# A change to a kernel

A Trainium2 kernel in Tile for eight cores. Each change is traced through the code before it is run; then its result is given, and at the end why.

## The inputs

From the reference program:

~~~python
kernel_name = 'mk_seq_postln_d1_jaxref_r8_536120'
~~~

The reference program's inputs, by name, type and shape, before any split over the cores:

~~~text
L0_attn_x: bfloat16 [1, 1024, 256]
L0_attn_w_aq: bfloat16 [16, 256, 128]
L0_attn_w_ak: bfloat16 [16, 256, 128]
L0_attn_w_av: bfloat16 [16, 256, 128]
L0_attn_w_ao: bfloat16 [16, 128, 256]
L0_ffn_router_w: bfloat16 [16, 256]
L0_ffn_router_bias: bfloat16 [16]
L0_ffn_Wu: bfloat16 [16, 256, 128]
L0_ffn_Wg: bfloat16 [16, 256, 128]
L0_ffn_Wd: bfloat16 [16, 128, 256]
L0_ffn_Su: bfloat16 [1, 256, 256]
L0_ffn_Sg: bfloat16 [1, 256, 256]
L0_ffn_Sd: bfloat16 [1, 256, 256]
~~~

## The kernel

This version passes the check below.

~~~python
import numpy as np
import ml_dtypes
from concourse import mybir
import concourse.bass as bass
BF = mybir.dt.bfloat16
F32 = mybir.dt.float32
F32R = mybir.dt.float32r
AF = mybir.ActivationFunctionType
ALU = mybir.AluOpType
T, M, D, NE = 1024, 256, 128, 16
CORES = ("core_a", "core_b", "hbm")
def input_shard_spec():
    return {
        "L0_attn_w_aq": (CORES, None, None),
        "L0_attn_w_ak": (CORES, None, None),
        "L0_attn_w_av": (CORES, None, None),
    }
def _consts():
    pos = np.arange(T, dtype=np.float32)
    dims = np.arange(D // 2, dtype=np.float32)
    freq = np.power(np.float32(1250.0), -dims / np.float32(D // 2)).astype(np.float32)
    rad = (pos[:, None] * freq[None, :]).astype(np.float32)
    cos = np.cos(rad).T
    sin = np.sin(rad).T
    cs = np.stack([sin, cos], 1).reshape(64, 2, 4, 256).transpose(0, 2, 1, 3).reshape(64, 4 * 512)
    ident = np.eye(128, dtype=np.float32)
    j = np.arange(128)[:, None]
    i = np.arange(128)[None, :]
    mask = np.where(i < j, -1e30, 0.0)
    cs = np.concatenate([cs, cs], 0)
    return np.ascontiguousarray(cs.astype(np.float32)), np.concatenate([ident, mask], 1).astype(ml_dtypes.bfloat16), ident
def kernel(tc, ins, outs):
    nc = tc.nc
    out = outs[0]
    x = ins["L0_attn_x"]
    cs_np, im_np, id_np = _consts()
    cs_d = nc.inline_tensor(cs_np, name="rope_cs")
    im_d = nc.inline_tensor(im_np, name="ident_mask")
    id_d = nc.inline_tensor(id_np, name="ident_f")
    groups = [list(range(8))]
    with (
        tc.sbuf_pool(name="sb", bufs=1) as sb,
        tc.sbuf_pool(name="wk", bufs=2) as wk,
        tc.psum_pool(name="pb", bufs=6) as pb,
        tc.psum_pool(name="po", bufs=2) as po,
    ):
        xs = sb.tile([128, 8, M], BF, name="xs")
        imt = sb.tile([128, 256], BF, name="imt")
        idf = sb.tile([128, 128], F32, name="idf")
        wq = sb.tile([128, 2, 2, 128], BF, name="wq")
        wk_ = sb.tile([128, 2, 2, 128], BF, name="wk_")
        wv = sb.tile([128, 2, 2, 128], BF, name="wv")
        cs = sb.tile([128, 4, 768], F32, name="cs")
        xr = x[0].rearrange("(b p) m -> p b m", p=128)
        def load_cs(eng, u):
            eng.dma_start(out=cs[:, u, 0:512], in_=cs_d[:, u * 512:(u + 1) * 512])
        nc.sync.dma_start(out=xs[:, 0:2], in_=xr[:, 0:2])
        nc.scalar.dma_start(out=imt[:], in_=im_d[:])
        nc.sync.dma_start(out=wk_[:], in_=ins["L0_attn_w_ak"].rearrange("h (p c) d -> p h c d", c=2))
        nc.scalar.dma_start(out=xs[:, 6:8], in_=xr[:, 6:8])
        load_cs(nc.sync, 0)
        nc.scalar.dma_start(out=wq[:], in_=ins["L0_attn_w_aq"].rearrange("h (p c) d -> p h c d", c=2))
        load_cs(nc.sync, 3)
        nc.sync.dma_start(out=xs[:, 2:6], in_=xr[:, 2:6])
        load_cs(nc.sync, 1)
        load_cs(nc.sync, 2)
        nc.sync.dma_start(out=wv[:], in_=ins["L0_attn_w_av"].rearrange("h (p c) d -> p h c d", c=2))
        nc.sync.dma_start(out=idf[:], in_=id_d[:])
        ident = imt[:, 0:128]
        mask = imt[:, 128:256]
        pid = nc.sync.partition_id()
        xo = sb.tile([64, 2, M], BF, name="xo")
        xh = x[0].rearrange("(g t) m -> t g m", g=2)
        nc.sync.dma_start(out=xo[:], in_=xh[bass.ds(pid * 64, 64)])
        wao = sb.tile([128, 16, M], BF, name="wao")
        nc.sync.dma_start(out=wao[:], in_=ins["L0_attn_w_ao"].rearrange("h d m -> d h m"))
        rwT = sb.tile([NE, M], BF, name="rwT")
        nc.sync.dma_start(out=rwT[:], in_=ins["L0_ffn_router_w"][:, :])
        rb = sb.tile([64, NE], BF, name="rb")
        nc.sync.dma_start(out=rb[:], in_=ins["L0_ffn_router_bias"][:].rearrange("(o e) -> o e", o=1).broadcast_to([64, NE]))
        wu = sb.tile([128, NE, 2, 128], BF, name="wu")
        wg = sb.tile([128, NE, 2, 128], BF, name="wg")
        nc.sync.dma_start(out=wu[:], in_=ins["L0_ffn_Wu"].rearrange("e (p c) f -> p e c f", c=2))
        nc.sync.dma_start(out=wg[:], in_=ins["L0_ffn_Wg"].rearrange("e (p c) f -> p e c f", c=2))
        su_w = sb.tile([128, 2, 256], BF, name="su_w")
        sg_w = sb.tile([128, 2, 256], BF, name="sg_w")
        nc.sync.dma_start(out=su_w[:], in_=ins["L0_ffn_Su"][0].rearrange("(p c) f -> p c f", c=2))
        nc.sync.dma_start(out=sg_w[:], in_=ins["L0_ffn_Sg"][0].rearrange("(p c) f -> p c f", c=2))
        wd = sb.tile([128, NE, M], BF, name="wd")
        nc.sync.dma_start(out=wd[:], in_=ins["L0_ffn_Wd"].rearrange("e f m -> f e m"))
        sd_w = sb.tile([128, 2, M], BF, name="sd_w")
        nc.sync.dma_start(out=sd_w[:], in_=ins["L0_ffn_Sd"][0].rearrange("(b f) m -> f b m", b=2))
        xT = sb.tile([128, 2, T], BF, name="xT")
        rot = {nm: sb.tile([128, 2, 2, T], BF, name="rot_" + nm) for nm in "qk"}
        va = sb.tile([128, 8, 2, 258], F32R, name="va")
        one32 = sb.tile([128, 32], F32, name="one32")
        nc.gpsimd.memset(one32[:], 1.0)
        nc.vector.tensor_copy(va[:, :, :, 256:258], one32[:].rearrange("p (b h o) -> p b h o", b=8, h=2))
        pT = sb.tile([128, 20, 2, 256], F32R, name="pT")
        send = [sb.tile([128, 8, 2, 2, 64], BF, name=f"send{g}") for g in range(2)]
        recv = [sb.tile([128, 8, 2, 2, 64], BF, name=f"recv{g}") for g in range(2)]
        w2 = {}
        def w_relayout(nm, w, engs):
            w_r = sb.tile([128, 2, 2, 2, 64], BF, name="w_r" + nm)
            for half in range(2):
                engs[half](w_r[:, :, half], w[:, :, :, half * 64:(half + 1) * 64].rearrange("p h c d -> p c h d"))
            w2[nm] = w_r
        def a_t(u):
            ts = slice(u * 256, (u + 1) * 256)
            tp = po.tile([128, 2, 256], BF, name="tp", tag="o")
            for cc in range(2):
                for b in range(2):
                    nc.tensor.transpose(tp[:, cc, b * 128:(b + 1) * 128], xs[:, u * 2 + b, cc::2], ident)
            (nc.vector.tensor_copy if u == 0 else nc.scalar.copy)(xT[:, :, ts], tp[:])
        fs = {}
        def a_neg(u):
            nc.scalar.mul(cs[:, u, 512:768], cs[:, u, 0:256], -1.0)
        def a_mm(u, nm):
            ts = slice(u * 256, (u + 1) * 256)
            ps = pb.tile([128, 2, 256], F32, name="ps", tag="big")
            for half in range(2):
                for cc in range(2):
                    nc.tensor.matmul(ps[:, half], lhsT=w2[nm][:, cc, half].rearrange("p h d -> p (h d)"),
                                     rhs=xT[:, cc, ts], start=(cc == 0), stop=(cc == 1))
            fs[u, nm, "ps"] = ps
        def a_m(u, nm):
            ps = fs.pop((u, nm, "ps"))
            m = wk.tile([128, 2, 2, 256], F32, name="m", tag="m", bufs=4)
            nc.vector.tensor_mul(m[:, 1], ps[:], cs[:, u, 0:512].rearrange("p (s t) -> p s t", s=2))
            nc.vector.tensor_mul(m[:, 0], ps[:], cs[:, u, 256:768].rearrange("p (s t) -> p s t", s=2))
            f = wk.tile([128, 2, 256], F32, name="f", tag="f", bufs=3)
            (nc.vector if (u, nm) == (3, "q") else nc.gpsimd).tensor_tensor(out=f[:], in0=m[:, :, 0], in1=m[:, :, 1], op=ALU.add)
            fs[u, nm] = f
        def a_h(u, nm):
            ts = slice(u * 256, (u + 1) * 256)
            nc.scalar.copy(rot[nm][:, 0, :, ts], fs[u, nm][:])
        def a_hl(u, nm):
            a_h(u, nm)
            a_l(u, nm)
        def a_l(u, nm):
            ts = slice(u * 256, (u + 1) * 256)
            f = fs.pop((u, nm))
            eng = nc.vector if (u == 3 or (nm == "k" and u > 0)) else nc.gpsimd
            eng.tensor_tensor(out=rot[nm][:, 1, :, ts], in0=f[:], in1=rot[nm][:, 0, :, ts], op=ALU.subtract)
        def a_v(u):
            ps = po.tile([128, 2, 256], F32, name="vps", tag="o")
            for b in range(2):
                tb = u * 2 + b
                for cc in range(2):
                    nc.tensor.matmul(ps[:, b], lhsT=xT[:, cc, tb * 128:(tb + 1) * 128],
                                     rhs=wv[:, :, cc, :], start=(cc == 0), stop=(cc == 1))
            pv = ps[:].rearrange("p b (h d) -> p b h d", h=2)
            tb = u * 2
            nc.scalar.copy(va[:, tb:tb + 2, :, 0:128], pv)
            fs[u, "v"] = pv
        def a_vl(u):
            tb = u * 2
            pv = fs.pop((u, "v"))
            nc.vector.tensor_sub(va[:, tb:tb + 2, :, 128:256], pv, va[:, tb:tb + 2, :, 0:128])
        def pidx(u, jb):
            return u * (u + 1) + jb
        def s_c(u, jp):
            sp = [pb.tile([128, 2, 256], F32, name=f"sp{h}", tag="big") for h in range(2)]
            diag = jp == u
            for k in range(2):
                jb = 2 * jp + k
                off = max(0, jb - 2 * u) * 128
                js = slice(jb * 128, (jb + 1) * 128)
                isl = slice(u * 256 + off, (u + 1) * 256)
                terms = [(half, kl, ql) for kl, ql in ((0, 0), (1, 0), (0, 1)) for half in range(2)]
                for n, (half, kl, ql) in enumerate(terms):
                    for h in range(2):
                        hp = slice(h * 64, (h + 1) * 64)
                        nc.tensor.matmul(sp[h][:, k, off:256], lhsT=rot["k"][hp, kl, half, js],
                                         rhs=rot["q"][hp, ql, half, isl], start=(n == 0), stop=(n == 5 and not diag))
                if diag:
                    for h in range(2):
                        nc.tensor.matmul(sp[h][:, k, off:off + 128], lhsT=ident, rhs=mask, start=False, stop=True)
            i0 = pidx(u, 2 * jp)
            for h in range(2):
                if not diag:
                    nc.scalar.activation(pT[:, i0:i0 + 2, h], sp[h][:], AF.Exp, scale=1.0 / 128.0)
                else:
                    nc.scalar.activation(pT[:, i0, h], sp[h][:, 0], AF.Exp, scale=1.0 / 128.0)
                    nc.scalar.activation(pT[:, i0 + 1, h, 128:256], sp[h][:, 1, 128:256], AF.Exp, scale=1.0 / 128.0)
        ots, ons = {}, {}
        def o_p(u, n):
            k, h = n // 2, n % 2
            ib = 2 * u + k
            op = pb.tile([128, 258], F32, name="op", tag="big")
            for jb in range(ib + 1):
                nc.tensor.matmul(op[:], lhsT=pT[:, pidx(u, jb), h, k * 128:(k + 1) * 128], rhs=va[:, jb, h, :],
                                 start=(jb == 0), stop=(jb == ib))
            rs = rsa[:, 4 * u + n:4 * u + n + 1]
            nc.vector.reciprocal(rs, op[:, 256:257])
            tl = wk.tile([128, 128], F32, name="tl", tag="tl", bufs=3)
            nc.scalar.activation(tl[:], op[:, 128:256], AF.Copy, scale=rs)
            ons[u, n] = op, rs, tl
        def o_n(u, n):
            op, rs, tl = ons[u, n]
            on = wk.tile([128, 128], F32, name="on", tag="on", bufs=4)
            nc.vector.scalar_tensor_tensor(out=on[:], in0=op[:, 0:128], scalar=rs, in1=tl[:],
                                           op0=ALU.mult, op1=ALU.add)
            ons[u, n] = on
        def o_t(u, n):
            if n == 0:
                ots[u] = po.tile([128, 2, 2, 128], F32, name="ot", tag="o")
            k, h = n // 2, n % 2
            nc.tensor.transpose(ots[u][:, h, k, :], ons.pop((u, n))[:], idf[:])
        def o_e(u):
            ot = ots.pop(u)
            s4 = slice(4 * (u % 2), 4 * (u % 2) + 4)
            hi, lo = (send[u // 2][:, s4, l].rearrange("p s h t -> p h s t") for l in range(2))
            otv = ot[:].rearrange("p h k (s t) -> p h (k s) t", t=64)
            nc.scalar.copy(hi, otv)
            nc.vector.tensor_sub(lo, otv, hi)
        def exchange(g):
            with tc.collective(replica_groups=groups, shared_outs=[recv[g][:]], sems=1) as cc:
                (s0,) = cc.sems
                n = cc.remote_dma_broadcast_einops(recv[g][:].rearrange("p r l h t -> p r (l h t)"),
                                                   send[g][:].rearrange("p s l h t -> p s (l h t)"),
                                                   remote_sem=s0, rearrange="R p S f -> S p R f")
                cc.wait_inc(s0, n, acquire=[recv[g][:]])
        rw = sb.tile([128, 2, NE], F32, name="rw")
        nhalf = sb.tile([64, 1], F32, name="nhalf")
        nc.gpsimd.memset(nhalf[:], -0.5)
        hT = [sb.tile([128, NE + 2, 64], BF, name=f"hT{g}") for g in range(2)]
        every = [sb.tile([64, 8, M + 2], BF, name=f"every{g}") for g in range(2)]
        rsa = sb.tile([128, 16], F32, name="rsa")
        def prep():
            rtp = po.tile([128, 2, NE], BF, name="rtp", tag="o")
            for c in range(2):
                nc.tensor.transpose(rtp[:, c, :], rwT[:, c::2], ident[0:NE, 0:NE])
            nc.vector.tensor_copy(rw[:], rtp[:])
        st = {}
        ones = sb.tile([128, 1], BF, name="ones")
        nc.gpsimd.memset(ones[:], 1.0)
        warm = sb.tile([128, 512], BF, name="warm")
        nc.gpsimd.memset(warm[:], 0.0)
        def spin(n):
            wp = pb.tile([128, 512], F32, name="wp", tag="big")
            for _ in range(n):
                nc.tensor.matmul(wp[:], lhsT=warm[:, 0:128], rhs=warm[:], start=True, stop=True)
        def ln_stats(g, src):
            bs = wk.tile([64, 6], F32, name="bs", tag="bs")
            nc.vector.bn_stats(out=bs[:], in_=src[:].rearrange("p c m -> p (c m)"))
            mv = wk.tile([64, 2], F32, name="mv", tag="mv")
            nc.vector.bn_aggr(out=mv[:], in_=bs[:])
            ve = wk.tile([64, 1], F32, name="ve", tag="ve")
            nc.vector.tensor_scalar(out=ve[:], in0=mv[:, 1:2], scalar1=1e-5, scalar2=None, op0=ALU.add)
            rstd = wk.tile([64, 1], F32, name="rstd", tag="rstd")
            nc.gpsimd.tensor_tensor(out=rstd[:], in0=ve[:], in1=nhalf[:], op=ALU.pow)
            st[g, "mv"], st[g, "rstd"], st[g, "src"] = mv, rstd, src
        def ln_norm(g, dst):
            nc.vector.tensor_scalar(out=dst, in0=st[g, "src"][:], scalar1=st[g, "mv"][:, 0:1], scalar2=st[g, "rstd"][:],
                                    op0=ALU.subtract, op1=ALU.mult)
        def r_mm(g, cc):
            if cc == 0:
                st[g, "rT"] = po.tile([128, 2, 64], F32, name="rT", tag="o")
            rT = st[g, "rT"]
            for c in (cc,):
                nc.tensor.matmul(rT[:, c], lhsT=xo[:, g, c::2], rhs=ident[0:64, 0:64], start=True, stop=False)
                for h in range(16):
                    for l in range(2):
                        nc.tensor.matmul(rT[:, c], lhsT=wao[:, h, c::2], rhs=recv[g][:, h // 2, l, h % 2],
                                         start=False, stop=(l == 1 and h == 15))
            if cc == 1:
                rv = wk.tile([128, 2, 64], F32, name="rv", tag="rv")
                nc.vector.tensor_copy(rv[:], rT[:])
                st[g, "rv"] = rv
        def r_t(g):
            rp = po.tile([64, 2, 128], F32, name="rp", tag="o")
            for c in range(2):
                nc.tensor.transpose(rp[:, c], st[g, "rv"][:, c], idf[:])
            ln_stats(g, rp)
        def x_n(g):
            x1 = wk.tile([64, 2, 128], F32, name="x1", tag="x1")
            ln_norm(g, x1[:])
            st[g, "x1"] = x1
        def x_t(g):
            x1 = st[g, "x1"]
            xp = po.tile([128, 2, 64], F32, name="xp", tag="o")
            for c in range(2):
                nc.tensor.transpose(xp[:, c], x1[:, c], idf[0:64, 0:64])
            x1Tf = wk.tile([128, 2, 64], F32, name="x1Tf", tag="x1Tf", bufs=2)
            nc.vector.tensor_copy(x1Tf[:], xp[:])
            x1T = wk.tile([128, 2, 64], BF, name="x1T", tag="x1T", bufs=2)
            nc.scalar.copy(x1T[:], x1Tf[:])
            st[g, "x1T"], st[g, "x1Tf"] = x1T, x1Tf
        def route(g):
            lg = pb.tile([64, NE], F32, name="lg", tag="big")
            for c in range(2):
                nc.tensor.matmul(lg[:], lhsT=st[g, "x1Tf"][:, c, :], rhs=rw[:, c, :], start=(c == 0), stop=(c == 1))
            lb = wk.tile([64, NE], F32, name="lb", tag="lb")
            nc.vector.tensor_add(lb[:], lg[:], rb[:])
            m8 = wk.tile([64, 8], F32, name="m8", tag="m8")
            nc.vector.max(out=m8[:], in_=lb[:])
            mk = wk.tile([64, NE], F32, name="mk", tag="mk")
            nc.vector.tensor_scalar(out=mk[:], in0=lb[:], scalar1=m8[:, 1:2], scalar2=None, op0=ALU.is_ge)
            ml = wk.tile([64, NE], F32, name="ml", tag="ml")
            ssum = wk.tile([64, 1], F32, name="ssum", tag="ssum")
            nc.vector.scalar_tensor_tensor(out=ml[:], in0=lg[:], scalar=-0.5, in1=mk[:], op0=ALU.mult, op1=ALU.mult, accum_out=ssum[:])
            th = wk.tile([64, NE], F32, name="th", tag="th")
            nc.scalar.activation(th[:], lg[:], AF.Tanh, bias=ssum[:])
            hm = wk.tile([64, NE], F32, name="hm", tag="hm")
            nc.vector.tensor_scalar(out=hm[:], in0=th[:], scalar1=1.0, scalar2=0.5, op0=ALU.add, op1=ALU.mult)
            comb = wk.tile([64, NE], BF, name="comb", tag="comb")
            nc.vector.tensor_mul(comb[:], hm[:], mk[:])
            st[g, "comb"] = comb
        def shared(g):
            x1T = st[g, "x1T"]
            ug = pb.tile([128, 2, 2, 64], F32, name="ug", tag="big")
            for k, w in ((0, su_w), (1, sg_w)):
                for b in range(2):
                    for c in range(2):
                        nc.tensor.matmul(ug[:, k, b], lhsT=w[:, c, b * 128:(b + 1) * 128], rhs=x1T[:, c, :],
                                         start=(c == 0), stop=(c == 1))
            sl = wk.tile([128, 512], BF, name="sl", tag="sl")
            nc.scalar.activation(sl[:, 0:128], ug[:, 0].rearrange("p a b -> p (a b)"), AF.Silu)
            nc.vector.tensor_mul(hT[g][:, NE:NE + 2, :].rearrange("p a b -> p (a b)"), sl[:, 0:128], ug[:, 1].rearrange("p a b -> p (a b)"))
        def up(g, q):
            x1T = st[g, "x1T"]
            for k, w in ((1, wg), (0, wu)):
                ug = pb.tile([128, 512], F32, name="ug", tag="big")
                for e in range(8):
                    for c in range(2):
                        nc.tensor.matmul(ug[:, e * 64:(e + 1) * 64], lhsT=w[:, 8 * q + e, c, :], rhs=x1T[:, c, :],
                                         start=(c == 0), stop=(c == 1))
                st[g, k, q] = ug
        def glu_c(g, q):
            comb = st[g, "comb"]
            cbp = pb.tile([128, 512], F32, name="cbp", tag="big")
            for e in range(8):
                nc.tensor.matmul(cbp[:, e * 64:(e + 1) * 64], lhsT=comb[:, 8 * q + e:8 * q + e + 1].broadcast_to([64, 128]),
                                 rhs=ident[0:64, 0:64], start=True, stop=True)
            cb = wk.tile([128, 512], BF, name="cb", tag="cb")
            nc.scalar.copy(cb[:], cbp[:])
            gc = wk.tile([128, 512], BF, name="gc", tag="gc")
            nc.vector.tensor_mul(gc[:], cb[:], st[g, 1, q][:])
            st[g, "gc", q] = gc
        def glu_s(g, q):
            sl = wk.tile([128, 512], BF, name="sl", tag="sl")
            nc.scalar.activation(sl[:], st[g, 0, q][:], AF.Silu)
            nc.vector.tensor_mul(hT[g][:, 8 * q:8 * q + 8, :].rearrange("p a b -> p (a b)"), st[g, "gc", q][:], sl[:])
        def down(g, part):
            if part == 0:
                st[g, "yT"] = po.tile([128, 2, 64], F32, name="yT", tag="o")
            yT = st[g, "yT"]
            if part < 2:
                items = ([(hT[g][:, NE + b, :], sd_w[:, b]) for b in range(2)] if part == 0 else [])
                items += [(hT[g][:, e, :], wd[:, e]) for e in range(8 * part, 8 * part + 8)]
                for c in range(2):
                    for n, (hh, w) in enumerate(items):
                        nc.tensor.matmul(yT[:, c], lhsT=w[:, c::2], rhs=hh, start=(part == 0 and n == 0 and c == 0),
                                         stop=(part == 1 and n == len(items) - 1 and c == 1))
        def y_t(g):
            yv = wk.tile([128, 2, 64], F32, name="yv", tag="yv")
            nc.vector.tensor_add(yv[:], st[g, "yT"][:], st[g, "x1Tf"][:])
            yp = po.tile([64, 2, 128], F32, name="yp", tag="o")
            for c in range(2):
                nc.tensor.transpose(yp[:, c], yv[:, c], idf[:])
            ln_stats(g, yp)
        def flag():
            le = wk.tile([128, 16], F32, name="le", tag="le")
            nc.vector.tensor_scalar(out=le[:], in0=rsa[:], scalar1=1e25, scalar2=None, op0=ALU.is_le)
            good = wk.tile([128, 1], F32, name="good", tag="good")
            nc.vector.scalar_tensor_tensor(out=le[:], in0=rsa[:], scalar=1e-25, in1=le[:], op0=ALU.is_ge, op1=ALU.mult,
                                           accum_out=good[:])
            bad = wk.tile([128, 1], BF, name="bad", tag="bad")
            nc.vector.tensor_scalar(out=bad[:], in0=good[:], scalar1=-1.0, scalar2=16.0, op0=ALU.mult, op1=ALU.add)
            st["bad"] = bad
        def flag_sum():
            fp = po.tile([64, 1], F32, name="fp", tag="o")
            nc.tensor.matmul(fp[:], lhsT=st["bad"][:].broadcast_to([128, 64]), rhs=ones[:], start=True, stop=True)
            fs_ = sb.tile([64, 2], BF, name="fs_")
            nc.vector.tensor_copy(fs_[:], fp[:].broadcast_to([64, 2]))
            st["fp"] = fs_
        def verdict():
            bi = wk.tile([1, 1], mybir.dt.int32, name="bi", tag="bi")
            nc.vector.reduce_max(out=bi[:], in_=every[1][0:1, :, M], axis=mybir.AxisListType.X)
            return nc.values_load(bi[:], min_val=0, max_val=2048)
        def exact():
            sw = cs[:].rearrange("p u f -> p (u f)")
            for ib in range(8):
                for h in range(2):
                    n = (ib + 1) * 128
                    hp = slice(h * 64, (h + 1) * 64)
                    isl = slice(ib * 128, n)
                    for c0 in range(0, n, 512):
                        w = min(512, n - c0)
                        last = c0 + w == n
                        ps = pb.tile([128, 512], F32, name="xs_ps", tag="big")
                        terms = [(half, kl, ql) for kl, ql in ((0, 0), (1, 0), (0, 1)) for half in range(2)]
                        for i, (half, kl, ql) in enumerate(terms):
                            nc.tensor.matmul(ps[:, 0:w], lhsT=rot["q"][hp, ql, half, isl], rhs=rot["k"][hp, kl, half, c0:c0 + w],
                                             start=(i == 0), stop=(i == 5 and not last))
                        if last:
                            nc.tensor.matmul(ps[:, w - 128:w], lhsT=mask, rhs=ident, start=False, stop=True)
                        nc.vector.tensor_copy(sw[:, c0:c0 + w], ps[:, 0:w])
                    mx = wk.tile([128, 1], F32, name="mx", tag="mx")
                    nc.vector.reduce_max(out=mx[:], in_=sw[:, 0:n], axis=mybir.AxisListType.X)
                    nb = wk.tile([128, 1], F32, name="nb", tag="nb")
                    nc.vector.tensor_scalar(out=nb[:], in0=mx[:], scalar1=-1.0 / 128.0, scalar2=None, op0=ALU.mult)
                    nc.scalar.activation(sw[:, 0:n], sw[:, 0:n], AF.Exp, bias=nb[:], scale=1.0 / 128.0)
                    for jb in range(ib + 1):
                        pp = pb.tile([128, 128], F32, name="pp", tag="big")
                        nc.tensor.transpose(pp[:], sw[:, jb * 128:(jb + 1) * 128], idf[:])
                        nc.vector.tensor_copy(pT[:, pidx(ib // 2, jb), h, (ib % 2) * 128:(ib % 2) * 128 + 128], pp[:])
            for u in (3, 2, 1, 0):
                for n in range(4):
                    o_p(u, n)
                    o_n(u, n)
                    o_t(u, n)
                o_e(u)
            exchange(1)
            exchange(0)
            for g in (1, 0):
                r_mm(g, 0); r_mm(g, 1); r_t(g); x_n(g); x_t(g); route(g); shared(g)
                for q in range(2):
                    up(g, q); glu_c(g, q); glu_s(g, q)
                down(g, 0); down(g, 1); y_t(g); fin(g)
        def fin(g):
            ob = wk.tile([64, M + 2], BF, name="ob", tag="ob")
            ln_norm(g, ob[:, 0:M].rearrange("p (m c) -> p c m", c=2))
            nc.vector.tensor_copy(ob[:, M:M + 2], st["fp"][:])
            with tc.collective(replica_groups=groups, shared_outs=[every[g][:]], sems=1) as cc:
                (s1,) = cc.sems
                n = cc.remote_dma_broadcast_einops(every[g][:], ob[:], remote_sem=s1, repeat="R p f -> S p R f")
                cc.wait_inc(s1, n, acquire=[every[g][:]])
            nc.sync.dma_start(out=out[0, g * 512:(g + 1) * 512].rearrange("(r p) m -> p r m", p=64), in_=every[g][:, :, 0:M])
        with tc.manual_schedule(engines={mybir.EngineType.PE, mybir.EngineType.Activation, mybir.EngineType.DVE, mybir.EngineType.Pool}):
            nc.scalar.preload_act_table(AF.Exp)
            w_relayout("k", wk_, [nc.vector.tensor_copy, nc.gpsimd.tensor_copy]); a_t(0); a_t(3); a_neg(0)
            w_relayout("q", wq, [nc.gpsimd.tensor_copy, nc.vector.tensor_copy]); a_neg(3)
            a_mm(0, "k"); a_mm(3, "q"); a_t(1); a_mm(3, "k")
            a_m(0, "k"); a_m(3, "q"); a_h(0, "k"); a_h(3, "q"); a_l(0, "k"); a_m(3, "k"); a_l(3, "q")
            a_t(2); a_mm(1, "k"); a_neg(1); a_neg(2); a_m(1, "k"); a_hl(3, "k")
            s_c(3, 0)
            a_mm(2, "k"); a_m(2, "k"); a_hl(1, "k"); a_mm(2, "q")
            s_c(3, 3)
            a_mm(1, "q"); a_v(0); a_m(2, "q"); a_hl(2, "k")
            s_c(3, 1)
            a_mm(0, "q"); a_v(1); a_vl(0); a_m(1, "q"); a_hl(2, "q")
            s_c(3, 2)
            a_v(2); a_v(3); a_vl(1); a_m(0, "q"); a_vl(2); a_vl(3); a_hl(1, "q")
            s_c(2, 0)
            a_hl(0, "q")
            pieces = [(u, n) for u in (3, 2, 1, 0) for n in range(4)]
            chunks = {0: (2, 1), 1: (2, 2), 4: (1, 0), 6: (1, 1), 8: (0, 0)}
            for i, p in enumerate(pieces):
                o_p(*p)
                if i in chunks:
                    s_c(*chunks[i])
                if i >= 1:
                    o_n(*pieces[i - 1])
                if i >= 2:
                    o_t(*pieces[i - 2])
                    if pieces[i - 2][1] == 3:
                        o_e(pieces[i - 2][0])
                        if pieces[i - 2][0] == 2:
                            prep()
                            exchange(1)
            o_n(0, 3); o_t(0, 2); o_t(0, 3); o_e(0); flag(); exchange(0)
            nc.scalar.preload_act_table(AF.Silu)
            r_mm(1, 0); r_mm(1, 1); spin(2); r_t(1); flag_sum()
            r_mm(0, 0); r_mm(0, 1); spin(2); x_n(1); x_t(1); r_t(0); route(1); shared(1)
            up(1, 0); x_n(0); glu_c(1, 0); up(1, 1); glu_s(1, 0)
            x_t(0); glu_c(1, 1); route(0); glu_s(1, 1); shared(0); down(1, 0)
            up(0, 0); down(1, 1); y_t(1); glu_c(0, 0); up(0, 1); glu_s(0, 0); fin(1); glu_c(0, 1); glu_s(0, 1); down(0, 0); spin(4); down(0, 1)
            y_t(0); fin(0)
            bad = verdict()
        with tc.If(bad > 0, preferred_fallthrough_block=False):
            exact()
~~~

## The check

Each version is built for the chip and then run in the instruction-level simulator with its race detector on. The run must end, and the outputs must be finite and agree with the reference within bounds. A version can fail by a data race, a semaphore race, a deadlock, NaN or inf, wrong values, a read of memory that it has not written, or a refusal by the build. The simulator fills memory that was never written with NaN and refuses most reads of bytes that still belong to an earlier tile. Tile gives a tile its slot at its first write; tiles of one tag take their slots in the order in which the code first writes them, while other ready work may be reordered; a deadlock over slots is found when the kernel is built. The race detector takes semaphore waits and drains, with what follows from them, as order. Queue order serves between TensorE's matmuls and transposes, except in the row-tile case below; on another engine it does not order a compute instruction's write after an earlier compute instruction's read, whatever the distance. It also counts as data races, when nothing orders them, two engines on one PSUM bank and 32-partition quadrant, reads included; two matmuls from different row tiles of one tiling mode into one bank and quadrant; and two Pool instructions in which different Q7 cores both read or both write the same 16 partitions, the cores being counted from each operand's start partition. A wait on an engine's compute instruction covers its earlier compute instructions. Most reads of SBUF or PSUM bytes last written under another tensor's name are refused, padding included.

## Change 1, to the kernel above

~~~diff
--- before.py
+++ after.py
@@ -214,6 +214,37 @@
             otv = ot[:].rearrange("p h k (s t) -> p h (k s) t", t=64)
             nc.scalar.copy(hi, otv)
             nc.vector.tensor_sub(lo, otv, hi)
+        rst, oTs, on2 = {}, {}, {}
+        def q_s(u):
+            sm = pb.tile([128, 2, 256], F32, name="sm", tag="big")
+            jbs = range(2 * u + 2)
+            for h in range(2):
+                for jb in jbs:
+                    off = max(0, jb - 2 * u) * 128
+                    nc.tensor.matmul(sm[:, h, off:256], lhsT=ones_r[:], rhs=pT[:, pidx(u, jb), h, off:256],
+                                     start=(h == 0 and jb == 0), stop=(h == 1 and jb == jbs[-1]))
+            rs = wk.tile([128, 2, 256], F32, name="rs2", tag="rs2")
+            nc.vector.reciprocal(rs[:], sm[:])
+            nc.sync.dma_start(out=rs_d[u:u + 1, :], in_=rs[0:1].rearrange("o h t -> o (h t)"))
+            nc.sync.dma_start(out=rsa[:, 4 * u:4 * u + 4], in_=rs_d[u, :].rearrange("(p c) -> p c", p=128))
+            rst[u] = rs
+        def q_v(u, h):
+            oT = po.tile([128, 256], F32, name="oT", tag="o")
+            jbs = range(2 * u + 2)
+            for jb in jbs:
+                off = max(0, jb - 2 * u) * 128
+                for l in range(2):
+                    nc.tensor.matmul(oT[:, off:256], lhsT=va[:, jb, h, l * 128:(l + 1) * 128], rhs=pT[:, pidx(u, jb), h, off:256],
+                                     start=(jb == 0 and l == 0), stop=(jb == jbs[-1] and l == 1))
+            oTs[u, h] = oT
+        def q_n(u, h):
+            on = wk.tile([128, 4, 64], F32, name="on2", tag="on2", bufs=3)
+            nc.vector.tensor_mul(on[:].rearrange("p s t -> p (s t)"), oTs.pop((u, h))[:], rst[u][:, h])
+            nc.scalar.copy(send[0][:, 4 * u:4 * u + 4, 0, h], on[:])
+            on2[u, h] = on
+        def q_e(u, h):
+            s4 = slice(4 * u, 4 * u + 4)
+            nc.vector.tensor_sub(send[0][:, s4, 1, h], on2.pop((u, h))[:], send[0][:, s4, 0, h])
         def exchange(g):
             with tc.collective(replica_groups=groups, shared_outs=[recv[g][:]], sems=1) as cc:
                 (s0,) = cc.sems
@@ -233,6 +264,11 @@
                 nc.tensor.transpose(rtp[:, c, :], rwT[:, c::2], ident[0:NE, 0:NE])
             nc.vector.tensor_copy(rw[:], rtp[:])
         st = {}
+        ones_f = sb.tile([128, 128], F32, name="ones_f")
+        nc.gpsimd.memset(ones_f[:], 1.0)
+        ones_r = sb.tile([128, 128], F32R, name="ones_r")
+        nc.gpsimd.tensor_copy(ones_r[:], ones_f[:])
+        rs_d = nc.dram_tensor("rs_d", (2, 512), F32)
         ones = sb.tile([128, 1], BF, name="ones")
         nc.gpsimd.memset(ones[:], 1.0)
         warm = sb.tile([128, 512], BF, name="warm")
@@ -370,7 +406,7 @@
             nc.vector.tensor_scalar(out=bad[:], in0=good[:], scalar1=-1.0, scalar2=16.0, op0=ALU.mult, op1=ALU.add)
             st["bad"] = bad
         def flag_sum():
-            fp = po.tile([64, 1], F32, name="fp", tag="o")
+            fp = pb.tile([64, 1], F32, name="fp", tag="big")
             nc.tensor.matmul(fp[:], lhsT=st["bad"][:].broadcast_to([128, 64]), rhs=ones[:], start=True, stop=True)
             fs_ = sb.tile([64, 2], BF, name="fs_")
             nc.vector.tensor_copy(fs_[:], fp[:].broadcast_to([64, 2]))
@@ -406,12 +442,18 @@
                         pp = pb.tile([128, 128], F32, name="pp", tag="big")
                         nc.tensor.transpose(pp[:], sw[:, jb * 128:(jb + 1) * 128], idf[:])
                         nc.vector.tensor_copy(pT[:, pidx(ib // 2, jb), h, (ib % 2) * 128:(ib % 2) * 128 + 128], pp[:])
-            for u in (3, 2, 1, 0):
+            for u in (3, 2):
                 for n in range(4):
                     o_p(u, n)
                     o_n(u, n)
                     o_t(u, n)
                 o_e(u)
+            for u in (1, 0):
+                q_s(u)
+                for h in range(2):
+                    q_v(u, h)
+                    q_n(u, h)
+                    q_e(u, h)
             exchange(1)
             exchange(0)
             for g in (1, 0):
@@ -445,8 +487,8 @@
             a_v(2); a_v(3); a_vl(1); a_m(0, "q"); a_vl(2); a_vl(3); a_hl(1, "q")
             s_c(2, 0)
             a_hl(0, "q")
-            pieces = [(u, n) for u in (3, 2, 1, 0) for n in range(4)]
-            chunks = {0: (2, 1), 1: (2, 2), 4: (1, 0), 6: (1, 1), 8: (0, 0)}
+            pieces = [(u, n) for u in (3, 2) for n in range(4)]
+            chunks = {0: (2, 1), 1: (2, 2), 3: (1, 0), 4: (1, 1), 5: (0, 0)}
             for i, p in enumerate(pieces):
                 o_p(*p)
                 if i in chunks:
@@ -457,16 +499,15 @@
                     o_t(*pieces[i - 2])
                     if pieces[i - 2][1] == 3:
                         o_e(pieces[i - 2][0])
-                        if pieces[i - 2][0] == 2:
-                            prep()
-                            exchange(1)
-            o_n(0, 3); o_t(0, 2); o_t(0, 3); o_e(0); flag(); exchange(0)
+            q_s(1); o_n(2, 3); o_t(2, 2); q_v(1, 0); o_t(2, 3); o_e(2); exchange(1)
+            q_v(1, 1); q_n(1, 0); q_s(0); q_n(1, 1); q_e(1, 0); q_v(0, 0); q_e(1, 1); q_v(0, 1)
+            q_n(0, 0); q_n(0, 1); q_e(0, 0); q_e(0, 1); exchange(0)
             nc.scalar.preload_act_table(AF.Silu)
-            r_mm(1, 0); r_mm(1, 1); spin(2); r_t(1); flag_sum()
-            r_mm(0, 0); r_mm(0, 1); spin(2); x_n(1); x_t(1); r_t(0); route(1); shared(1)
-            up(1, 0); x_n(0); glu_c(1, 0); up(1, 1); glu_s(1, 0)
-            x_t(0); glu_c(1, 1); route(0); glu_s(1, 1); shared(0); down(1, 0)
-            up(0, 0); down(1, 1); y_t(1); glu_c(0, 0); up(0, 1); glu_s(0, 0); fin(1); glu_c(0, 1); glu_s(0, 1); down(0, 0); spin(4); down(0, 1)
+            prep()
+            r_mm(1, 0); r_mm(1, 1); r_t(1); flag(); flag_sum()
+            r_mm(0, 0); x_n(1); r_mm(0, 1); x_t(1); r_t(0); route(1); shared(1); up(1, 0); x_n(0); x_t(0)
+            glu_c(1, 0); glu_s(1, 0); up(1, 1); route(0); shared(0); up(0, 0); glu_c(1, 1); glu_s(1, 1); down(1, 0)
+            glu_c(0, 0); glu_s(0, 0); up(0, 1); down(1, 1); y_t(1); glu_c(0, 1); glu_s(0, 1); fin(1); down(0, 0); down(0, 1)
             y_t(0); fin(0)
             bad = verdict()
         with tc.If(bad > 0, preferred_fallthrough_block=False):
~~~

### Trace

1. The hunks, in order.
   - New q_s/q_v/q_n/q_e: one "big" PSUM tile `sm`, "o" PSUM tiles `oT`, new SBUF tags "rs2" (2 bufs) and "on2" (3 bufs), DMAs through `rs_d` into `rsa`, and writes to `send[0]`.
   - New `ones_f`, `ones_r` and the DRAM tensor `rs_d`.
   - `fp` moves from `po` to `pb`.
   - exact(): blocks u=1,0 use the q path.
   - The pieces list stops at u=2, and chunks move to 3, 4 and 5.
   - The tail is reordered: prep after the second exchange, flag after r_t(1), spin calls dropped.

2. Does `sm` accumulate correctly? `sm` is 2·256·4 = 2048 bytes, one bank. For u=1, h=0, jb=0, start clears the bits of the whole bank and writes columns 0–255. jb=1 has off 0 and adds. jb=2 has off 0 and adds. jb=3 has off 128 and adds into 128–255. For h=1, jb=0, start is false and the bits are clear, so it overwrites. The Trainium skill's PSUM page states that `first_mm` on the first matmul only works for groups on disjoint columns. For u=0 the offsets are 0 and 128. This closes.

3. Is every pT byte that is read written? A diagonal pair writes `pT[:, i0, h]` whole and `pT[:, i0 + 1, h, 128:256]`. q_s and q_v read `off:256`, with off=128 exactly at jb=2u+1. For u=1 the indices are 2..5, and for u=0 they are 0 and 1. They are filled by chunks (1,0), (1,1), (0,0) at i=3, 4, 5, ahead of q_s(1) and q_s(0) on PE. The reads match the writes.

4. Is oT the right value? lhsT is `va[:, jb, h, l*128:...]` with partition j and 128 columns d; rhs is pT with partition j and columns i. The output is [d, i], summed over the hi and lo parts. `sm` holds the sum over j on every partition, so multiplying by `rst[u][:, h]` normalizes each column. The result goes to `send[0][:, 4u:4u+4, 0, h]`, shape [128,4,64], token block s then t. The former o_e used the same s and t order. q_e writes the remainder at l=1. u=1 fills s 4..7 and u=0 fills s 0..3. This is sound.

5. Who writes `rsa`? Columns 8..15 come from reciprocals in o_p. Columns 4..7 and 0..3 come from the DMA of `rs_d[u]` split (128,4), 512 values. flag reads all 16 columns, counts to 16, and does not care about the permutation. The bytes are all written under the name rsa before flag in program order, and Tile follows that tile.

6. Are the two `rs_d` DMAs ordered? One writes `rs_d[u:u+1]`, the next reads `rs_d[u, :]`, both issued from SP. The Trainium skill's DMA page states that a shared queue does not order a dependent read; the completion semaphore must be waited on. `rs_d` is a plain `nc.dram_tensor`, not a pool tile. The printed lines do not show whether the dependency tracker covers it. It stays a possible race only.

7. "o" slots (two). ot3 is released by o_e(3); ot2 takes a slot; oT(1,0) takes the other; oT(1,1) takes ot2's slot after o_e(2); oT(0,0) follows q_n(1,0); oT(0,1) follows q_n(1,1). Each release stands earlier in DVE and ACT order. Then rtp, rT1, rp1 (after the rw copy), rT0 (after rv), xp1 (after x_n(1)), rp0, xp0, yT1, yp1, yT0, yp0. Each freeing instruction precedes the taker. No cycle.

8. "big" slots (six). The worst stretch is up(1,1), route(0), shared(0), up(0,0), glu_c(1,1). wg11, wu11, wg00 and wu00 are held, four in all; lg0 and ug0 have been consumed; cbp11 takes a fifth. glu_s(1,1) then frees two. glu_c(0,0) and up(0,1) hold at most five. This closes, since slots come from a free pool. on2's fourth tile needs on2(1,0), which q_e(1,0) releases earlier.

9. Operands: `ones_r` is F32R, written by a Pool copy from `ones_f`, both SBUF; the matmul pairs F32R with F32R. The reciprocal takes one PSUM input. q_n has one PSUM and one SBUF input. All are legal for their engines.

10. Does SBUF still hold everything? New bytes per partition: rs2 2·2048 = 4096, on2 3·1024 = 3072, ones_f 512, ones_r 512, in all 8192. Nothing is taken out; `warm` keeps its 1024 bytes though spin is no longer called.

11. The bufs=1 pool before the change, running: xs, imt, idf, wq/wk_/wv 8192; cs 12288 → 20480; xo → 21504; wao → 29696; rwT, rb → 30240; wu, wg → 46624; su_w, sg_w → 48672; wd → 56864; sd_w → 57888; xT → 61984; rot → 78368; va 16512 → 94880; one32 → 95008; pT 40960 → 135968; send and recv 16384 → 152352; two w_r → 154400; rw, nhalf → 154560; hT 4608 → 159168; every 8256 → 167424; rsa, ones, warm, fs_ → 168576.

12. The wk pool: m 4·4096 → 184960; f 6144 → 191104; tl 1536 → 192640; on 2048 → 194688; eighteen small tags padded to 32 bytes, 768·2 → 196224; rv 1024, x1 2048, x1Tf 1024, x1T 512 → 200832; sl, cb, gc 2048 each → 206976; yv 1024 → 208000; ob 2·544 → 209088. The SBUF page gives 224 KiB less a 16 KiB descriptor scratch, 208 KiB = 212992. The passing version has 3904 bytes spare, which agrees. With 8192 more the total is 217280, over by 4288.

13. Can tags overlap in time to save this? Pools are all open over the whole kernel, and each tag owns its bufs slots; exact() at the end uses cs, pT, m-era pools and the new tags under the same pools. No printed line shares bytes between tags.

14. Weighing: arithmetic, slots and schedule hold up. The `rs_d` order is open, but would be met only after a build. The space total exceeds the usable 208 KiB by 4288 bytes on every schedule and is met first, unless the scratch reserve is smaller than stated. The forecast is a refusal for lack of SBUF space.

Verdict before the run: the build refuses it (chance of passing: 33 in 100).

### Result

The version was refused by the build.

~~~text
ValueError: Not enough space for pool "wk" with 46.5625 kb per partition, max_allocated=0 in MemoryType.SB. There was 42.21875 kb per partition left
Pool allocated at kernel.py:52
~~~

## Trying a fix

Step 12 found this fault, and steps 10 and 13 set it up: the message's 46.5625 kb is step 12's 40512 bytes plus 7168 for "rs2" and "on2", against 42.21875 kb left, 4448 bytes short. The repair puts both tiles under "m" and "f", idle by then.

~~~diff
--- before.py
+++ after.py
@@ -224,5 +224,5 @@
                     nc.tensor.matmul(sm[:, h, off:256], lhsT=ones_r[:], rhs=pT[:, pidx(u, jb), h, off:256],
                                      start=(h == 0 and jb == 0), stop=(h == 1 and jb == jbs[-1]))
-            rs = wk.tile([128, 2, 256], F32, name="rs2", tag="rs2")
+            rs = wk.tile([128, 2, 256], F32, name="rs2", tag="m", bufs=4)
             nc.vector.reciprocal(rs[:], sm[:])
             nc.sync.dma_start(out=rs_d[u:u + 1, :], in_=rs[0:1].rearrange("o h t -> o (h t)"))
@@ -239,5 +239,5 @@
             oTs[u, h] = oT
         def q_n(u, h):
-            on = wk.tile([128, 4, 64], F32, name="on2", tag="on2", bufs=3)
+            on = wk.tile([128, 4, 64], F32, name="on2", tag="f", bufs=3)
             nc.vector.tensor_mul(on[:].rearrange("p s t -> p (s t)"), oTs.pop((u, h))[:], rst[u][:, h])
             nc.scalar.copy(send[0][:, 4 * u:4 * u + 4, 0, h], on[:])
~~~

The wk pool returns to 39.5625 kb, below the 42.21875 kb left. The rs2 tile (2048 bytes) fits an m slot of 4096, and on2 (1024) an f slot of 2048. The last m and f readers precede q_s(1) in code order, and bufs stay 4 and 3, so no slot cycle appears. The remaining risk is what the refusal hid: the order of the two rs_d DMAs, and the rearranged tail. Chance of passing: 68 in 100.

The patched version passed the check.

The patched version passed: "wk" fits, and neither the slot order nor the rearranged tail was refused; it was not run on a chip. The patch cures the fault for the check and gives up nothing that the change set out to do. By the arithmetic both lines are needed: `rs2` moved alone stays 352 bytes over, `on2` alone 1376. Neither was run alone. The unused `warm` still holds 1024 bytes.

## Why change 1 failed

The deciding rule is borne out by the message's total, which equals the sum counted this way: tiles of one tag share `bufs` slots of the largest tile's size, so without `offset=` each new tag brings its own slots, and all SBUF pools open at the same time must fit together. Before the change the two new tags were absent and "sb" was 1024 bytes smaller, so the kernel fitted.

On a chip. The build refuses this version, so no program exists and nothing reaches a chip.

The trace in hindsight. The forecast of the trace was right. Steps 10 to 12 decided it; their "wk" total, 217280 − 169600 = 47680, is exactly the message's.

Step 12, "over by 4288", which step 14 repeats: the shortfall is 4448. Its "3904 bytes spare" is 43232 + 1024 − 40512 = 3744. Both rest on 212992 usable bytes; the message leaves 160 fewer than the printed tiles and the 208 KiB figure give, and no printed line shows who takes them.

Step 8, "glu_s(1,1) then frees two": of the "big" tiles `glu_s` reads only `st[g, 0, q]`, so it frees one; the other is freed by the multiply in `glu_c`. Its count of five stands.

Step 6 named a second place, left open: the `rs_d` DMA pair is still in the patched version, and the check raised nothing there. That settles nothing about the chip.

To carry over. When a change adds new pool tags to a kernel whose SBUF is nearly full, add each new tag's `bufs` times its largest tile, plus the new single tiles, and compare the sum with the space left in bytes; without `offset=`, a new tag costs slots even if an old tag's tiles are dead by then.
